# A change to a kernel

A Trainium2 kernel in Tile for eight cores. Each change is traced through the code before it is run; then its result is given, and at the end why.

## The inputs

From the reference program:

~~~python
kernel_name = 'mk_hybrid_d1_jaxref_r8_85cd35'
~~~

The reference program's inputs, by name, type and shape, before any split over the cores:

~~~text
L0_attn_a_x: bfloat16 [2, 2048, 128]
L0_attn_a_Wqkv: bfloat16 [384, 128]
L0_attn_a_Wproj: bfloat16 [128, 128]
L0_attn_a_bproj: bfloat16 [128]
L0_attn_b_W_pe: bfloat16 [8, 62]
L0_attn_b_b_pe: bfloat16 [62]
L0_attn_b_stt_energy: bfloat16 [1, 16, 1, 31]
L0_attn_b_W_fc: bfloat16 [128, 128]
L0_attn_b_gamma: bfloat16 [128]
L0_attn_b_beta: bfloat16 [128]
L0_ffn_ln_gamma: bfloat16 [128]
L0_ffn_ln_beta: bfloat16 [128]
L0_ffn_router_w: bfloat16 [8, 128]
L0_ffn_w12: bfloat16 [8, 1024, 128]
L0_ffn_w3: bfloat16 [8, 128, 512]
~~~

## The kernel

This version passes the check below. Parts that the changes do not touch are left out, as marked.

~~~python
from contextlib import ExitStack, contextmanager
import concourse.bass as bass
from concourse import mybir
from concourse.libnrt import PhysicalAddress, get_dma_mask_from_physical
from concourse.masks import make_identity
from concourse.replica_groups import logical_to_physical_core_id
BF = mybir.dt.bfloat16
F32 = mybir.dt.float32
I32 = mybir.dt.int32
U32 = mybir.dt.uint32
AF = mybir.ActivationFunctionType
ALU = mybir.AluOpType
AX = mybir.AxisListType
ET = mybir.EngineType
ALL = [list(range(8))]
NT = 4
CAP = 1280.0
def input_shard_spec():
    return {
        "L0_attn_a_x": ("core_a", ("core_b", "hbm"), None),
        "L0_ffn_w12": (None, ("core_a", "core_b", "hbm"), None),
        "L0_ffn_w3": (None, ("core_a", "core_b", "hbm"), None),
    }
def kernel(tc, ins, outs):
    nc = tc.nc
    ins = {k: v[:] for k, v in ins.items()}
    V, S, G, T = nc.vector, nc.scalar, nc.gpsimd, nc.tensor
    def flat(ap):
        return ap.rearrange("p a b -> p (a b)")
    @contextmanager
    def after(*engines):
        with ExitStack() as st:
            for e in engines:
                prev = next((i for i in reversed(nc.cur_bb.bb.instructions) if i.engine == e), None)
                if prev is not None:
                    st.enter_context(tc.issue_after(prev))
            yield
    @contextmanager
    def ordered(*engines):
        bb = nc.cur_bb
        last = bb.bb.instructions[-1]
        yield
        assert nc.cur_bb is bb
        traced = bb.bb.instructions
        start = next(k for k in reversed(range(len(traced))) if traced[k] is last) + 1
        prev = {}
        for i in traced[start:]:
            if i.engine in engines:
                if i.engine in prev:
                    tc.add_manual_dep(i, prev[i.engine].name, mybir.DependencyInfo(mybir.DependencyClass.NoSync, mybir.DependencyReason.DATA), reason="ordered")
                prev[i.engine] = i
    def spin(n, ps):
        for _ in range(n):
            T.matmul(ps, ident[:], mask8[:].rearrange("p a b -> p (a b)").unsqueeze(1).broadcast_to([128, 2, 128]), start=True, stop=True, skip_group_check=True)
    def warm(n, bank):
        jk = banks[bank].tile([128, 2, 128], F32, name="jk", tag="bank")
        spin((n + 1) // 2, jk[:])
    STRICT = (ET.PE, ET.DVE, ET.Activation)
# ... lines 59 to 63 left out
    ):
        banks = [psum.enter_context(tc.psum_pool(name=f"bank{i}", bufs=1, reuse_waits="tile")) for i in range(8)]
        class Rot:
            def __init__(self, *idx):
                self.idx, self.k = idx, 0
            def tile(self, shape, dtype, name, tag=None):
                p = banks[self.idx[self.k % len(self.idx)]]
                self.k += 1
                return p.tile(shape, dtype, name=name, tag="bank")
        xb = cp.tile([128, NT, 128], BF, name="xb")
        nc.sync.dma_start(out=xb[:].rearrange("p (a b) c -> p a (b c)", b=2), in_=ins["L0_attn_a_x"].rearrange("o (a p b) c -> p (o a) (b c)", p=128, b=2))
        wq_raw = cp.tile([128, 3, 128], BF, name="wq_raw")
        nc.scalar.dma_start(out=wq_raw[:], in_=ins["L0_attn_a_Wqkv"].rearrange("(j e) c -> e j c", e=128))
        w12_raw = cp.tile([128, 8, 128], BF, name="w12_raw")
        nc.sync.dma_start(out=w12_raw[:], in_=ins["L0_ffn_w12"].rearrange("e f d -> f e d"))
        w3_raw = cp.tile([128, 512], BF, name="w3_raw")
        nc.scalar.dma_start(out=w3_raw[:], in_=ins["L0_ffn_w3"].rearrange("e d f -> (e d) f"))
        wp_raw = cp.tile([128, 128], BF, name="wp_raw")
        nc.sync.dma_start(out=wp_raw[:], in_=ins["L0_attn_a_Wproj"])
        bproj_row = cp.tile([1, 128], BF, name="bproj_row")
        nc.sync.dma_start(out=bproj_row[:], in_=ins["L0_attn_a_bproj"].unsqueeze(0))
        ident = cp.tile([128, 128], BF, name="ident")
        make_identity(nc, ident[:])
        eps = cp.tile([128, 3], F32, name="eps")
        for i, v in enumerate((1e-5, 1e-10, 1e-6)):
            V.memset(eps[:, i : i + 1], v)
        nident = cp.tile([128, 128], BF, name="nident")
        ones = cp.tile([128, 128], BF, name="ones")
        V.memset(ones[:], 1.0)
        maskh = cp.tile([128, 16], BF, name="maskh")
# ... lines 94 to 96 left out
        mask8 = cp.tile([128, 16, 8], BF, name="mask8")
        G.tensor_copy(mask8[:], maskh[:].unsqueeze(2).broadcast_to([128, 16, 8]))
        pid = G.partition_id()
        i8 = cp.tile([128, 8], I32, name="i8")
        G.iota(i8[:], pattern=[[1, 8]], base=0, channel_multiplier=0)
        r8 = cp.tile([128, 8], F32, name="r8")
        G.tensor_copy(r8[:], i8[:])
        i84 = cp.tile([128, 2, 4], I32, name="i84")
        G.iota(i84[:], pattern=[[0, 2], [1, 4]], base=0, channel_multiplier=0)
        q8 = cp.tile([128, 8], F32, name="q8")
        G.tensor_copy(q8[:], flat(i84[:]))
        pidf = cp.tile([128, 1], F32, name="pidf")
        G.tensor_copy(pidf[:], r8[:, bass.ds(pid, 1)])
        qf = cp.tile([128, 1], F32, name="qf")
        G.tensor_copy(qf[:], q8[:, bass.ds(pid, 1)])
        b4f = cp.tile([128, 1], F32, name="b4f")
        G.tensor_tensor(b4f[:], pidf[:], qf[:], ALU.subtract)
        b4e = cp.tile([128, 1], F32, name="b4e")
        G.tensor_scalar(b4e[:], b4f[:], 4.0, None, ALU.add)
        ge4 = cp.tile([128, 8], F32, name="ge4")
        G.tensor_scalar(ge4[:], r8[:], b4f[:], None, ALU.is_ge)
        sel_bt = cp.tile([128, 8], F32, name="sel_bt")
        G.tensor_scalar(sel_bt[:], r8[:], b4e[:], None, ALU.is_lt)
        G.tensor_tensor(sel_bt[:], sel_bt[:], ge4[:], ALU.mult)
        def stat_tiles(nm):
            return (
                op.tile([128, NT, 6], F32, name=nm + "st"),
                op.tile([128, NT, 2], F32, name=nm + "mv"),
                op.tile([128, NT], F32, name=nm + "rs"),
            )
        def stat(s, xt, n):
            V.bn_stats(s[0][:, n, :], xt[:, n, :])
            V.bn_aggr(s[1][:, n, :], s[0][:, n, :])
        def rstd(s, mul, which, a=0, b=NT):
            S.activation(s[2][:, a:b], s[1][:, a:b, 1], AF.Abs_reciprocal_sqrt, bias=eps[:, which : which + 1], scale=mul)
        def preload(func, after):
            d = wp.tile([128, 1], F32, name="dummy")
            S.activation(d[:], after, func)
        def norm(out, xt, s, n, eng=None):
            (eng or V).tensor_scalar(out, xt, s[1][:, n, 0:1], s[2][:, n : n + 1], ALU.subtract, ALU.mult)
        def late_consts(c):
            tri2 = c["tri2"] = cp.tile([128, 2, 256], BF, name="tri2")
            for b in range(2):
                G.affine_select(out=tri2[:, b, :].rearrange("p (u v) -> p u v", u=2), in_=ones[:].unsqueeze(1).broadcast_to([128, 2, 128]), pattern=[[128, 2], [1, 128]], compare_op=ALU.is_ge, fill=0.0, base=-b, channel_multiplier=-2)
            pm1f = cp.tile([128, 1], F32, name="pm1f")
            G.tensor_scalar(pm1f[:], pidf[:], -1.0, None, ALU.add)
            selp = c["selp"] = cp.tile([128, 2, 8], F32, name="selp")
            G.tensor_tensor(selp[:, 0], sel_lt[:], ge4[:], ALU.mult)
# ... lines 145 to 147 left out
            base_s = cp.tile([128, 1], F32, name="base_s")
            G.tensor_scalar(base_s[:], qf[:], 512.0, None, ALU.mult)
            iu = cp.tile([128, 5], I32, name="iu")
            G.iota(iu[:], pattern=[[128, 5]], base=-29, channel_multiplier=1)
            cntf = cp.tile([128, 5], F32, name="cntf")
            G.tensor_scalar(cntf[:], iu[:], base_s[:], None, ALU.add)
            posm = cp.tile([128, 1], F32, name="posm")
            G.tensor_scalar(posm[:], cntf[:, 0:1], 0.5, None, ALU.is_gt)
            G.tensor_scalar(cntf[:, 0:1], cntf[:, 0:1], 1.0, None, ALU.max)
            c["cntf"], c["posm"] = cntf, posm
            c["invc"] = cp.tile([128, 640], F32, name="invc")
            wblk = c["wblk"] = cp.tile([128, 62, 16], BF, name="wblk")
            G.tensor_tensor(wblk[:], wpe_rep[:].unsqueeze(2).broadcast_to([128, 62, 16]), maskh[:].unsqueeze(1).broadcast_to([128, 62, 16]), ALU.mult)
            bpeh = cp.tile([1, 62], BF, name="bpeh")
            G.tensor_copy(bpeh[:, 31:62], bpe_row[:, 31:62])
            G.tensor_scalar(bpeh[:, 0:31], bpe_row[:, 0:31], 0.5, None, ALU.mult)
            c["brow"] = cp.tile([128, 62, 16], BF, name="brow")
            c["bpeh"] = bpeh
            c["sttk"] = cp.tile([128, 31, 16], BF, name="sttk")
            CW = c["CW"] = cp.tile([128, 16, 8, 2, 9], BF, name="CW")
            cwo = c["cwo"] = cp.tile([128, 128], BF, name="cwo")
            G.memset(cwo[:], 1.0)
            band = c["band"] = cp.tile([128, 192], BF, name="band")
            bnd = cp.tile([64, 192], BF, name="bnd")
# ... lines 172 to 175 left out
            c["we"] = [cp.tile([128, 8, 64], BF, name=f"we{n}") for n in range(NT)]
            for n in range(NT):
                G.memset(c["we"][n][:, :, 62:64], 0.0)
            c["oall"] = op.tile([128, 8, 2, 256], BF, name="oall")
            c["cid"] = cp.tile([128, 544, 2], BF, name="cid")
            G.memset(c["cid"][:, 542:544, :], 0.0)
        def late_pieces(c):
            rcn = cp.tile([128, 5], F32, name="rcn")
            dg = c["dg"] = cp.tile([128, 5, 128], F32, name="dg")
            def counts():
                V.reciprocal(rcn[:], c["cntf"][:])
                V.tensor_tensor(rcn[:, 0:1], rcn[:, 0:1], c["posm"][:], ALU.mult)
            def diag(*js):
                def f():
                    for j in js:
                        G.tensor_scalar(dg[:, j, :], identf[:], rcn[:, j : j + 1], None, ALU.mult)
                return f
            def one(i):
                return lambda: G.tensor_scalar(c["CW"][:, :, :, i, 8:9].rearrange("p a b c -> p (a b) c"), c["cwo"][:].unsqueeze(2), par[:, i : i + 1], None, ALU.mult)
            def brow():
                G.tensor_scalar(nident[:], ident[:], -1.0, None, ALU.mult)
                G.memset(c["brow"][:], 0.0)
                G.tensor_copy(c["brow"][0:1], c["bpeh"][:].unsqueeze(2).broadcast_to([1, 62, 16]))
            def sttk():
                G.tensor_copy(c["sttk"][:], stt_hk[:].rearrange("p h k -> p k h"))
            return {11: brow, 12: sttk, 13: counts, 15: diag(0), 17: diag(1), 18: diag(2), 20: diag(3), 22: diag(4), 26: one(0), 28: one(1)}
        rep8 = cp.tile([8, 16, 8], BF, name="rep8")
        G.tensor_copy(rep8[:], ident[0:8, 0:8].unsqueeze(1).broadcast_to([8, 16, 8]))
        wf_raw = cp.tile([128, 128], BF, name="wf_raw")
        rt_raw = cp.tile([8, 128], BF, name="rt_raw")
        lngb_b = cp.tile([128, 2], BF, name="lngb_b")
        wpe8 = cp.tile([8, 62], BF, name="wpe8")
        bpe_row = cp.tile([1, 62], BF, name="bpe_row")
        stt_hk = cp.tile([128, 16, 31], BF, name="stt_hk")
        gb_bc = cp.tile([128, 2, 128], BF, name="gb_bc")
# ... lines 211 to 220 left out
        W12 = cp.tile([128, 8, 8, 128], BF, name="W12")
        W3 = cp.tile([128, 8, 4, 128], BF, name="W3")
        kve = op.tile([128, 8, 9], F32, name="kve")
        x1 = op.tile([128, NT, 128], F32, name="x1")
        s1 = stat_tiles("m1")
        C = {}
        identf = cp.tile([128, 128], F32, name="identf")
        lngb = cp.tile([128, 2], F32, name="lngb")
        ebase = cp.tile([128, 4], F32, name="ebase")
        onesf = cp.tile([128, 128], F32, name="onesf")
        tri_s = cp.tile([128, 128], BF, name="tri_s")
        tri = cp.tile([128, 128], BF, name="tri")
        sel_lt = cp.tile([128, 8], F32, name="sel_lt")
        wpe_rep = cp.tile([128, 62], BF, name="wpe_rep")
        wfcT = cp.tile([128, 128], BF, name="wfcT")
        rtT = cp.tile([128, 8], BF, name="rtT")
        par = cp.tile([128, 2], F32, name="par")
        alt = cp.tile([1, 2, 128], BF, name="alt")
        def pool_consts():
            make_identity(nc, identf[:])
            G.tensor_copy(lngb[:], lngb_b[:])
            G.memset(onesf[:], 1.0)
            G.memset(ebase[:], 2.718281828459045)
            G.affine_select(out=tri[:], in_=ones[:], pattern=[[1, 128]], compare_op=ALU.is_ge, fill=0.0, base=0, channel_multiplier=-1)
            G.affine_select(out=tri_s[:], in_=ones[:], pattern=[[1, 128]], compare_op=ALU.is_ge, fill=0.0, base=-1, channel_multiplier=-1)
            G.tensor_scalar(sel_lt[:], r8[:], pidf[:], None, ALU.is_lt)
        pp0, pp1, pj0, pj1, pt_ = Rot(0, 1), Rot(3, 4), Rot(2), Rot(5), Rot(6, 7)
        if True:
            wqT = cp.tile([128, 3, 128], BF, name="wqT")
            xn = op.tile([128, NT, 128], BF, name="xn")
            xnT = op.tile([128, 512], BF, name="xnT")
            phik = op.tile([128, NT, 128], BF, name="phik")
            vx = op.tile([128, NT, 129], BF, name="vx")
            phiq = op.tile([128, 512], BF, name="phiq")
            w12m = cp.tile([128, 8, 128], BF, name="w12m")
            w3m = cp.tile([128, 4, 128], BF, name="w3m")
            wprojT = cp.tile([128, 128], BF, name="wprojT")
            kvm = op.tile([128, 16, 8], F32, name="kvm")
            kvs = op.tile([128, 9], F32, name="kvs")
            sa = stat_tiles("a")
            def phi_act(ps):
                e = wp.tile([128, 512], BF, name="phie", bufs=3)[:, 0 : ps.shape[1]]
                S.activation(e, ps, AF.Exp)
                return e
            def phi_dve(out, ps, e):
                V.tensor_scalar(e, e, 1.0, None, ALU.min)
                V.scalar_tensor_tensor(out, ps, 0.0, e, ALU.max, ALU.add)
            with ordered(*STRICT):
                preload(AF.Abs_reciprocal_sqrt, eps[:, 0:1])
                pt = pt_.tile([128, 1024], BF, name="pt", tag="t")
# ... lines 271 to 280 left out
                ptx = [pt_.tile([128, 1024], BF, name=f"ptx{i}", tag="t") for i in range(2)]
# ... lines 282 to 286 left out
                kps = [p_.tile([128, 2, 128], F32, name=f"kps{i}", tag="p") for i, p_ in enumerate((pp0, pp1))]
                for n in range(NT):
                    T.matmul(kps[n // 2][:, n % 2, :], xnT[:, 128 * n : 128 * n + 128], wqT[:, 1, :], start=True, stop=True)
                vps = pp0.tile([128, 512], F32, name="vps", tag="p")
# ... lines 291 to 296 left out
                pt12 = pt_.tile([128, 1024], BF, name="pt12", tag="t")
# ... lines 298 to 300 left out
                qps = pp1.tile([128, 512], F32, name="qps", tag="p")
                T.matmul(qps[:], wqT[:, 0, :], xnT[:], start=True, stop=True)
                kvps = pp0.tile([128, 129], F32, name="kvps", tag="p")
# ... lines 304 to 306 left out
                V.tensor_copy(kvs[:, 8:9], kvps[:, 128:129])
                V.tensor_reduce(kvs[:, 0:8], kvm[:].rearrange("p h m -> p m h"), AX.X, ALU.add)
                eq = phi_act(qps[:])
                phi_dve(phiq[:], qps[:], eq)
                pt3 = pt_.tile([128, 1024], BF, name="pt3", tag="t")
# ... lines 312 to 317 left out
                prj = [p_.tile([128, 2, 128], F32, name=f"prj{i}", tag="prj") for i, p_ in enumerate((pj0, pj1))]
# ... lines 319 to 322 left out
                ptw = pt_.tile([128, 1024], BF, name="ptw", tag="t")
# ... lines 324 to 328 left out
                wrp = pp1.tile([128, 64], F32, name="wrp", tag="p")
# ... lines 330 to 339 left out
                def send12(i):
                    cc.remote_dma_broadcast_einops(W12[:, :, 2 * i : 2 * i + 2, :], w12m[:, 2 * i : 2 * i + 2, :], remote_sem=s[i], repeat="R p e f -> S p R e f")
# ... lines 342 to 353 left out
            with ordered(*STRICT):
                kvt = op.tile([128, 8, 9], F32, name="kvt")
                V.tensor_tensor(kvt[:], kve[:], sel_bt[:].unsqueeze(2).broadcast_to([128, 8, 9]), ALU.mult)
                kvsum = op.tile([128, 9], F32, name="kvsum")
                V.tensor_reduce(kvsum[:], kvt[:].rearrange("p r f -> p f r"), AX.X, ALU.add)
                KS = op.tile([128, 128], BF, name="KS")
                V.tensor_scalar(KS[:], flat(mask8[:]), kvsum[:, 8:9], None, ALU.mult)
                warm(14, 6)
                KV = op.tile([128, 16, 8], BF, name="KV")
                V.tensor_tensor(KV[:], kvsum[:, 0:8].unsqueeze(1).broadcast_to([128, 16, 8]), mask8[:], ALU.mult)
                attT = op.tile([128, 512], BF, name="attT")
                dn, oo = [], []
                for i in range(2):
                    d_ = (pp0, pp1)[i].tile([128, 256], F32, name=f"dn{i}", tag="p")
                    T.matmul(d_[:], KS[:], phiq[:, 256 * i : 256 * i + 256], start=True, stop=True)
                    dn.append(d_)
                for i in range(2):
                    o_ = (pp0, pp1)[i].tile([128, 256], F32, name=f"oo{i}", tag="p")
                    T.matmul(o_[:], flat(KV[:]), phiq[:, 256 * i : 256 * i + 256], start=True, stop=True)
                    oo.append(o_)
                warm(18, 6)
                for i in range(2):
                    cs_ = slice(256 * i, 256 * i + 256)
                    dq = wp.tile([128, 256], F32, name="dq")
# ... lines 378 to 391 left out
                xh1 = op.tile([128, NT, 128], F32, name="xh")
                def x1_copy(i):
                    S.copy(x1[:, 2 * i : 2 * i + 2, :], prj[i][:])
                for n in range(NT):
                    norm(xh1[:, n, :], prj[n // 2][:, n % 2, :], s1, n)
        def moe(xh, nm, xin, done, hook=None, first=None, act_half=1, split=False, ahead=2):
            pg, pu, pm = Rot(0, 1, 2), Rot(3, 4, 5), Rot(6, 7)
            items = [(e, c, None) for e in range(7) for c in range(4)]
            items += [(7, (0, 1), 0), (7, (2, 3), 0), (7, (0, 1), 1), (7, (2,), 1), (7, (3,), 1)] if split else [(7, c, None) for c in range(4)]
            N = len(items)
            at = [0.0]
            for it in items:
                at.append(at[-1] + (1.0 if it[2] is None else 0.5 * len(it[1])))
            cols = lambda a: slice(0, 512) if a is None else slice(256 * a, 256 * a + 256)
            tiles = lambda a: range(NT) if a is None else range(2 * a, 2 * a + 2)
            with ordered(*STRICT):
                ptf = [pm.tile([128, 256], F32, name=f"ptf{i}", tag="m") for i in range(2)]
                xT = op.tile([128, 512], BF, name="xT")
                xTb = op.tile([128, 512], F32, name="xTb")
                xlo = op.tile([128, 512], BF, name="xlo")
# ... lines 412 to 415 left out
                def early_mm(ks, half=slice(0, 256)):
                    for k in ks:
                        early[k] = (pg.tile([128, 512], F32, name="g", tag="g"), pu.tile([128, 512], F32, name="u", tag="u"))
                        if not act_half and k == 0:
                            spin(3, early[k][0][:, 256:512].rearrange("p (a b) -> p a b", a=2))
                        for j in range(2):
                            T.matmul(early[k][j][:, half], W12[:, 4 * j + k, 0, :], xT[:, half], start=True, stop=True)
                for i in range(2):
                    half = slice(256 * i, 256 * i + 256)
                    for n in () if act_half else tiles(i):
                        T.transpose(ptf[i][:, 128 * (n % 2) : 128 * (n % 2) + 128], xh[:, n, :], identf[:])
                    if i == 1:
                        S.activation(xT[:, half], ptf[i][:], AF.Identity, bias=lngb[:, 1:2], scale=lngb[:, 0:1])
                    else:
                        V.tensor_scalar(xT[:, half], ptf[i][:], lngb[:, 0:1], lngb[:, 1:2], ALU.mult, ALU.add)
                    if i == 0 and act_half:
                        early_mm(range(ahead))
                    elif i and not act_half:
                        early_mm(range(ahead))
                if first is not None:
                    for i in range(2):
                        first(i)
                for i in range(2):
                    G.tensor_scalar(xTb[:, 256 * i : 256 * i + 256], xT[:, 256 * i : 256 * i + 256], lngb[:, 1:2], None, ALU.subtract)
                hs, ys, finished = {}, {}, []
                gate = op.tile([128, NT, 8], F32, name="gate")
                acc = op.tile([128, NT, 128], F32, name=nm + "acc")
                def ffn1(k):
                    e, c, a = items[k]
                    if a is not None:
                        w = 256 * len(c)
                        g = pg.tile([128, 512], F32, name="g", tag="g")[:, 0:w]
                        u = pu.tile([128, 512], F32, name="u", tag="u")[:, 0:w]
                        for o, b in ((g, 0), (u, 4)):
                            for i, ci in enumerate(c):
                                T.matmul(o[:, 256 * i : 256 * i + 256], W12[:, b + ci, e, :], xT[:, cols(a)], start=True, stop=True)
                        sg = wp.tile([128, 512], BF, name="sg", bufs=4)[:, 0:w]
                        S.activation(sg, g, AF.Silu)
                        hs[k] = sg, u
                        return
                    t = cols(a)
                    w = t.stop - t.start
                    g0, u0 = early.pop(k, (None, None))
                    v = slice(256, 512) if g0 else slice(0, w)
                    t = slice(256, 512) if g0 else t
                    g = (g0 or pg.tile([128, 512], F32, name="g", tag="g"))[:, 0:w]
                    T.matmul(g[:, v], W12[:, c, e, :], xT[:, t], start=True, stop=True)
                    sg = wp.tile([128, 512], BF, name="sg", bufs=4)[:, 0:w]
                    S.activation(sg, g, AF.Silu)
                    u = (u0 or pu.tile([128, 512], F32, name="u", tag="u"))[:, 0:w]
                    T.matmul(u[:, v], W12[:, 4 + c, e, :], xT[:, t], start=True, stop=True)
                    if k == 31 and not split:
                        ub = wp.tile([128, 256], BF, name="ub")
                        S.copy(ub[:], u[:, 256:512])
                        u = u, ub
                    if k in (1, 3, 5, 7):
                        ub = wp.tile([128, 512], BF, name="ub")
                        S.copy(ub[:], u)
                        u = ub[:]
                    hs[k] = sg, u
                def hmul(k):
                    sg, u = hs[k]
                    h = wp.tile([128, 512], BF, name="h", bufs=9)[:, 0 : sg.shape[1]]
                    if k == 31 and not split:
                        V.tensor_tensor(h[:, 0:256], sg[:, 0:256], u[0][:, 0:256], ALU.mult)
                        h1 = wp.tile([128, 256], BF, name="h1", bufs=1)
                        G.tensor_tensor(h1[:], sg[:, 256:512], u[1][:], ALU.mult)
                        hs[k] = h, h1
                        return
                    V.tensor_tensor(h, sg, u, ALU.mult)
                    hs[k] = h
                def ffn2(k):
                    e, c, a = items[k]
                    if a == 1 and c[0] == 0:
                        ys[e] = pu.tile([128, NT, 128], F32, name="yl", tag="u")
                    elif e not in ys:
                        ys[e] = pm.tile([128, NT, 128], F32, name="y", tag="m")
                    y = ys[e]
                    if k == 31 and not split:
                        return
                    h = hs.pop(k)
                    cc_ = (c,) if a is None else c
                    for j, ci in enumerate(cc_):
                        for i, n in enumerate(tiles(a)):
                            T.matmul(y[:, n, :], h[:, 256 * j + 128 * i : 256 * j + 128 * i + 128], W3[:, :, ci, 16 * e : 16 * e + 16], start=(ci == 0 and i == 0), stop=(ci == 3), skip_group_check=True)
                    if cc_[-1] == 3:
                        finished.append((e, a))
                yws = {}
                def evacuate(e, i):
                    y = ys[e]
                    if i == 0 or e not in yws:
                        yws[e] = wp.tile([128, NT, 128], F32, name="yw", bufs=3)
                    for n in (2 * i, 2 * i + 1):
                        S.activation(yws[e][:, n, :], y[:, n, :], AF.Copy, scale=gate[:, n, e : e + 1])
                    if e >= 5:
                        half = slice(2 * i, 2 * i + 2)
                        G.tensor_tensor(acc[:, half, :], yws[e][:, half, :], acc[:, half, :], ALU.add)
                    elif i == 1:
                        G.tensor_tensor(acc[:], yws[e][:], (xin if e == 0 else acc)[:], ALU.add)
                lg = pm.tile([128, NT, 8], F32, name="lg", tag="m")
                cps = pm.tile([128, NT + 1, 8], F32, name="cps", tag="m")
                lgs = op.tile([128, NT, 8], F32, name="lgs")
                srt = op.tile([128, NT, 8], F32, name="srt")
                sri = op.tile([128, NT, 8], U32, name="sri")
                idx = op.tile([128, NT, 2], F32, name="idx")
                oh = op.tile([128, 2, NT, 8], F32, name="oh")
                mask = op.tile([128, NT, 8], BF, name="mask")
                posl = op.tile([128, NT + 1, 8], F32, name="posl")
                cev = op.tile([128, 8, 8], F32, name=nm + "cev")
                d2 = op.tile([128, NT], F32, name="d2")
                sm = op.tile([128, NT], F32, name="sm")
                p12 = op.tile([128, 2, NT], F32, name="p12")
                gw = op.tile([128, 2, NT, 8], F32, name="gw")
                cm = op.tile([128, 8, 8], F32, name="cm")
                pre = op.tile([128, 8], F32, name="pre")
                kept = op.tile([128, NT, 8], F32, name="kept")
                def r_low(i):
                    if True:
                        V.scalar_tensor_tensor(xlo[:, 256 * i : 256 * i + 256], ptf[i][:], lngb[:, 0:1], xTb[:, 256 * i : 256 * i + 256], ALU.mult, ALU.subtract)
                def r_logits(i):
                    for n in (2 * i, 2 * i + 1):
                        T.matmul(lg[:, n, :], xT[:, 128 * n : 128 * n + 128], rtT[:], start=True, stop=False)
                        T.matmul(lg[:, n, :], xlo[:, 128 * n : 128 * n + 128], rtT[:], start=False, stop=True)
                def r_max():
                    V.tensor_scalar(lgs[:], lg[:], -1e4, 1e4, ALU.max, ALU.min)
                    for n in range(NT):
                        V.max(srt[:, n, :], lgs[:, n, :])
                def r_index():
                    for n in range(NT):
                        V.max_index(sri[:, n, :], srt[:, n, :], lgs[:, n, :])
                    G.tensor_copy(idx[:], sri[:, :, 0:2])
                def r_onehot():
                    V.tensor_tensor(
                        oh[:].rearrange("p k n e -> p n k e"),
                        r8[:].unsqueeze(1).unsqueeze(1).broadcast_to([128, NT, 2, 8]),
                        idx[:].unsqueeze(3).broadcast_to([128, NT, 2, 8]),
                        ALU.is_equal,
                    )
                    G.tensor_tensor(mask[:], oh[:, 0], oh[:, 1], ALU.add)
                def r_count():
                    with after(ET.Pool):
                        G.tensor_tensor(d2[:], srt[:, :, 1], srt[:, :, 0], ALU.subtract)
                        G.tensor_tensor(d2[:], ebase[:], d2[:], ALU.pow)
                        G.tensor_scalar(sm[:], d2[:], 1.0, 1e-12, ALU.add, ALU.add)
                    for n in range(NT):
                        T.matmul(cps[:, NT, :], ones[:], mask[:, n, :], start=(n == 0), stop=(n == NT - 1))
                    for n in range(NT):
                        a, b = divmod(n, 2)
                        for m in range(2 * a):
                            T.matmul(cps[:, n, :], ones[:], mask[:, m, :], start=(m == 0), stop=False)
                        T.matmul(cps[:, n, :], (tri if b else tri_s)[:], mask[:, 2 * a, :], start=(a == 0), stop=False)
                        T.matmul(cps[:, n, :], tri_s[:], mask[:, 2 * a + 1, :], start=False, stop=True)
                def r_exchange():
                    V.tensor_copy(posl[:], cps[:])
                    with tc.collective(replica_groups=ALL, shared_outs=[cev[:]], sems=1) as cc:
                        (rsem,) = cc.sems
                        cc.remote_dma_broadcast_einops(cev[:], posl[:, NT, :], remote_sem=rsem, repeat="R p f -> S p R f")
                        cc.wait_inc(rsem, 16, acquire=[cev[:]])
                def r_gate():
                    V.reciprocal(p12[:, 0], sm[:])
                    G.tensor_tensor(p12[:, 1], d2[:], p12[:, 0], ALU.mult)
                    G.tensor_tensor(gw[:], oh[:], p12[:].unsqueeze(3).broadcast_to([128, 2, NT, 8]), ALU.mult)
                    G.tensor_tensor(gate[:], gw[:, 0], gw[:, 1], ALU.add)
                def r_prefix():
                    G.tensor_tensor(cm[:], cev[:], sel_lt[:].unsqueeze(2).broadcast_to([128, 8, 8]), ALU.mult)
                    V.tensor_reduce(pre[:], cm[:].rearrange("p r e -> p e r"), AX.X, ALU.add)
                    V.tensor_scalar(pre[:], pre[:], -1.0, CAP - 0.5, ALU.mult, ALU.add)
                def r_kept():
                    V.tensor_tensor(kept[:], posl[:, 0:NT, :], pre[:].unsqueeze(1).broadcast_to([128, NT, 8]), ALU.is_lt)
                    G.tensor_tensor(gate[:], gate[:], kept[:], ALU.mult)
                steps = {1: [lambda: r_low(0)], 2: [lambda: r_logits(0), lambda: r_low(1)], 3: [lambda: r_logits(1), r_max], 4: [r_index], 5: [r_onehot], 6: [r_count], 7: [r_exchange], 8: [r_gate], 9: [r_prefix], 10: [r_kept]}
                todo, k2, freed = [], 0, {-2: 0, -1: 0}
                for j in range(N + 4):
                    k = at[min(j, N)] + 0.5 * max(0, j - N) * (2 - split)
                    if j < N:
                        ffn1(j)
                    for f in steps.get(j, []):
                        f()
                    if 1 <= j <= N:
                        hmul(j - 1)
                    if j >= 11:
                        for e, a in [f for f in finished]:
                            if e < 6:
                                todo += [(e, 0), (e, 1)]
                            elif e == 6 and split:
                                todo.append((6, 0))
                            elif e == 6 and j >= 32:
                                for n in (0, 1):
                                    V.scalar_tensor_tensor(acc[:, n, :], ys[6][:, n, :], gate[:, n, 6:7], acc[:, n, :], ALU.mult, ALU.add)
                                evacuate(6, 1)
                            elif e == 7:
                                assert not todo or split
                                done(a, ys[7], acc, gate)
                            else:
                                continue
                            finished.remove((e, a))
                        if split and j == N:
                            for n in (2, 3):
                                V.scalar_tensor_tensor(acc[:, n, :], ys[6][:, n, :], gate[:, n, 6:7], acc[:, n, :], ALU.mult, ALU.add)
                        for _ in range(2 if j < 13 else 1):
                            if todo:
                                e, i = todo.pop(0)
                                evacuate(e, i)
                                if i == 1:
                                    freed[e] = k + 2
                    n2 = 0
                    lag = (3 if k < 28 else 1) if split else (3 if k < 28 else 4)
                    while k2 < min(N, j) and at[k2] <= k - lag and (items[k2][0] in ys or freed.get(items[k2][0] - 2, 99) <= k) and (n2 < 2 or k > 29):
                        ffn2(k2)
                        k2 += 1
                        n2 += 1
                    if hook and j in hook:
                        with after(ET.Pool, ET.SP):
                            hook[j]()
                assert k2 == N, k2
                def last(a):
                    for b in range(2):
                        T.matmul(ys[7][:, 2 * a + b, :], hs[31][a][:, 128 * b : 128 * b + 128], W3[:, :, 3, 112:128], start=False, stop=True, skip_group_check=True)
                if not split:
                    done(ys[7], acc, gate, last)
                else:
                    for e, a in finished:
                        assert e == 7
                        done(a, ys[7], acc, gate)
        x2 = op.tile([128, NT, 128], F32, name="x2")
        sb = stat_tiles("b")
        def done1(y, acc, gate, last):
            last(0)
            last(1)
            preload(AF.Abs_reciprocal_sqrt, eps[:, 0:1])
            def add(n):
                V.scalar_tensor_tensor(x2[:, n, :], y[:, n, :], gate[:, n, 7:8], acc[:, n, :], ALU.mult, ALU.add)
            def bn(n):
                V.bn_stats(sb[0][:, n, :], x2[:, n, :])
            def ag(n):
                V.bn_aggr(sb[1][:, n, :], sb[0][:, n, :])
            for f, n in ((add, 0), (add, 1), (bn, 0), (add, 2), (bn, 1), (ag, 0), (add, 3), (ag, 1), (bn, 2), (bn, 3), (ag, 2), (ag, 3)):
                f(n)
                if f is ag and n % 2:
                    rstd(sb, 1.0, 0, n - 1, n + 1)
        moe(xh1, "m1", x1, done1, late_pieces(C), x1_copy)
        x3 = op.tile([128, NT, 128], F32, name="x3")
        s2 = stat_tiles("m2")
        tri2, selp, invc, wblk, brow, sttk, _, CW, band, cid = (C[k] for k in ("tri2", "selp", "invc", "wblk", "brow", "sttk", "par", "CW", "band", "cid"))
        xh2 = op.tile([128, NT, 128], F32, name="xh2")
        dg = C["dg"]
        pg, pu, pt_, pm = Rot(0, 1), Rot(2, 3), Rot(4, 5), Rot(6, 7)
        with ordered(*STRICT):
            ipss = []
            for h_ in range(2):
                ips = pt_.tile([128, 512], F32, name="ips", tag="m")
                w_ = 512 if h_ == 0 else 128
                T.matmul(ips[:, 0:w_], onesf[:], dg[:].rearrange("p a b -> p (a b)")[:, 512 * h_ : 512 * h_ + w_], start=True, stop=True)
                ipss.append(ips)
            for h_ in range(2):
                w_ = 512 if h_ == 0 else 128
                S.copy(invc[:, 512 * h_ : 512 * h_ + w_], ipss[h_][:, 0:w_])
            preload(AF.Tanh, sb[2][:, 2:3])
            warm(8, 0)
            ybh = op.tile([128, NT, 128], BF, name="ybh")
            ybl = op.tile([128, NT, 128], BF, name="ybl")
            yb = op.tile([128, NT, 128], F32, name="yb")
            x2b = op.tile([128, NT, 128], F32, name="x2b")
            cs = pm.tile([128, 512], F32, name="cs", tag="m")
            for n in range(NT):
                norm(ybh[:, n, :], x2[:, n, :], sb, n)
                a, b = divmod(n, 2)
                if n == 2:
                    for m in range(2):
                        T.matmul(cs[:, 256:512], ybh[:, m, :], ones[:].unsqueeze(1).broadcast_to([128, 2, 128]), start=(m == 0), stop=False)
                T.matmul(cs[:, 256 * a : 256 * a + 256], ybh[:, n, :], tri2[:, b, :], start=(n == 0), stop=(b == 1))
            warm(8, 1)
            tail = op.tile([128, 30], F32, name="tail")
            V.tensor_copy(tail[:], cs[:, 482:512])
            te = op.tile([128, 8, 30], F32, name="te")
            with tc.collective(replica_groups=ALL, shared_outs=[te[:]], sems=1) as cc:
                (rsem,) = cc.sems
                cc.remote_dma_broadcast_einops(te[:], tail[:], remote_sem=rsem, repeat="R p f -> S p R f")
                with after(ET.Pool):
                    norm(yb[:, 0, :], x2[:, 0, :], sb, 0, G)
                cc.wait_inc(rsem, 16, acquire=[te[:]])
            gps, dpss, ths, ens = [], [], {}, {}
            def g_mm(n):
                gp = pg.tile([128, 496], F32, name="gp", tag="g")
                T.matmul(gp[:], ones[:], brow[:, 31:62, :].rearrange("p k h -> p (k h)"), start=True, stop=False)
                gps.append(gp)
            def d_mm(n):
                dps = pu.tile([128, 496], F32, name="dps", tag="u")
                T.matmul(dps[:], ones[:], brow[:, 0:31, :].rearrange("p k h -> p (k h)"), start=True, stop=False)
                dpss.append(dps)
            def bias_mm(n):
                g_mm(n)
                d_mm(n)
            eps_ = {}
            def e_stt(n):
                eps_[n] = banks[(7, 6, 4, 5)[n]].tile([128, 31, 16], F32, name="ep", tag="bank")
                T.matmul(eps_[n][:], ident[:], sttk[:], start=True, stop=False, skip_group_check=True)
            bias_mm(0)
            bias_mm(1)
            e_stt(0)
            warm(10, 5)
            jp = op.tile([128, 2, 8], F32, name="jp")
            pre2 = op.tile([128, 2], F32, name="pre2")
            ciT = op.tile([128, 512], BF, name="ciT")
            cih = op.tile([128, 30], BF, name="cih")
            V.tensor_tensor(jp[:], te[:, :, 29].unsqueeze(1).broadcast_to([128, 2, 8]), selp[:], ALU.mult)
            V.tensor_reduce(pre2[:], jp[:], AX.X, ALU.add)
            for n in range(NT):
                V.scalar_tensor_tensor(ciT[:, 128 * n : 128 * n + 128], cs[:, 128 * n : 128 * n + 128], pre2[:, 0:1], invc[:, 30 + 128 * n : 158 + 128 * n], ALU.add, ALU.mult)
            vpid = V.partition_id()
            prev = (vpid + 7) % 8
            V.scalar_tensor_tensor(cih[:], te[:, bass.ds(prev, 1), :].rearrange("p a f -> p (a f)"), pre2[:, 1:2], invc[:, 0:30], ALU.add, ALU.mult)
            cidf = cid[:].rearrange("p u i -> p (u i)")
            def windows_pe(hb):
                pw = banks[6 - hb].tile([128, 8, 128], BF, name="pw", tag="bank")
                for b in range(8):
                    w0 = 64 * (8 * hb + b)
                    T.transpose(pw[:, b, :], cidf[:, w0 : w0 + 128], ident[:])
                return pw
            def windows_act(hb, pw, i, eng):
                pwv = pw[:].rearrange("p b (i q d) -> p b i q d", i=2, q=8)[:, :, i]
                dst = CW[:, 8 * hb : 8 * hb + 8, :, i, 0:8]
                if eng is S:
                    S.activation(dst, pwv, AF.Copy, scale=par[:, i : i + 1])
                else:
                    eng.tensor_scalar(dst, pwv, par[:, i : i + 1], None, ALU.mult)
            cv = op.tile([128, NT, 128], BF, name="cv")
            cvT = op.tile([128, 512], BF, name="cvT")
            vg = op.tile([128, NT, 128], F32, name="vg")
            sc = stat_tiles("c")
            Bts = []
            def gate_mm(n):
                T.matmul(gps[n][:], ciT[:, 128 * n : 128 * n + 128], wblk[:, 31:62, :].rearrange("p k h -> p (k h)"), start=False, stop=True)
            def dyn_mm(n):
                T.matmul(dpss[n][:], ciT[:, 128 * n : 128 * n + 128], wblk[:, 0:31, :].rearrange("p k h -> p (k h)"), start=False, stop=True)
            def e_tanh(n):
                ths[n] = wp.tile([128, 496], BF, name="th")
                S.activation(ths[n][:], gps[n][:], AF.Tanh, scale=0.5)
            def e_mul(n):
                ens[n] = wp.tile([128, 31, 16], BF, name="en", bufs=4)
                V.scalar_tensor_tensor(ens[n][:].rearrange("p k h -> p (k h)"), ths[n][:], 1.0, dpss[n][:], ALU.add, ALU.mult)
            def e_add(n):
                T.matmul(eps_[n][:], ident[:], ens[n][:], start=False, stop=True, skip_group_check=True)
            mxs = {}
            def e_max(n):
                mxs[n] = wp.tile([128, 16], BF, name="mx", bufs=4)
                V.tensor_reduce(mxs[n][:], eps_[n][:].rearrange("p k h -> p h k"), AX.X, ALU.max)
            def e_sub(n):
                T.matmul(eps_[n][:], nident[:], mxs[n][:].unsqueeze(1).broadcast_to([128, 31, 16]), start=False, stop=True, skip_group_check=True)
            def e_exp(n):
                S.activation(wes[n][:, :, 0:62].rearrange("p q j -> p j q"), eps_[n][:].rearrange("p k (i q) -> p (k i) q", i=2), AF.Exp)
            wes, wps, wTs, ats = C["we"], {}, {}, {}
            def w_trans(n):
                wps[n] = banks[n % 2].tile([128, 8, 128], BF, name="wps", tag="bank")
                for q in range(4):
                    T.transpose(wps[n][:, q, :], wes[n][:, 2 * q : 2 * q + 2, :].rearrange("p q j -> p (q j)"), ident[:])
            def w_copy(n, eng):
                if n % 2 == 0:
                    wTs[n // 2] = wp.tile([128, 2, 4, 128], BF, name="wT")
                (eng.copy if eng is S else eng.tensor_copy)(wTs[n // 2][:, n % 2], wps[n][:, 0:4, :])
            shs = {}
            def w_shift(a, hf):
                wv = wTs[a][:].rearrange("p n c (b t) -> p t (n c) b", t=32)
                for r in range(2):
                    shs[a, hf, r] = banks[(2, 3, 7, 4)[2 * hf + r]].tile([128, 16, 8, 4], F32, name="sh", tag="bank")
                for k in range(16):
                    t = 16 * hf + k
                    for r in range(2):
                        rows = slice(64 * r, 64 * r + 64)
                        T.matmul(shs[a, hf, r][:, k], band[rows, 62 - 2 * t : 190 - 2 * t], wv[rows, t], start=True, stop=True, tile_position=(64 * r, 0), skip_group_check=True)
            def w_at(a, hf, r, eng):
                if a not in ats:
                    ats[a] = wp.tile([128, 2, 4, 2, 4, 32], BF, name="at")
                dst = ats[a][:, :, :, r, :, 16 * hf : 16 * hf + 16].rearrange("p n c b t -> p (n c) b t")
                (eng.copy if eng is S else eng.tensor_copy)(dst, shs[a, hf, r][:].rearrange("p t c b -> p c b t"))
            gate_mm(0)
            dyn_mm(0)
# ... lines 793 to 853 left out
            G.tensor_tensor(ybl[:], yb[:], ybh[:], ALU.subtract)
            G.tensor_tensor(x2b[:], x2[:], gb_bc[:, 1:2, :].broadcast_to([128, NT, 128]), ALU.add)
            fcs, pos, ptcs = {}, {}, {}
            def c_res(a):
                fc = banks[a].tile([128, 2, 128], F32, name="fc", tag="bank")
                for y in (ybh, ybl):
                    T.matmul(fc[:], ident[:], y[:, a : a + 2, :], start=(y is ybh), stop=False, skip_group_check=True)
                for n in (a, a + 1):
                    fcs[n] = fc[:, n - a, :]
            def c_conv(n, w=0):
                at = ats[n // 2][:, n % 2].rearrange("p c r b t -> p (c r) b t")
                bank = banks[(6, 6, 5, 6)[n]].tile([128, 512], F32, name="po", tag="bank")
                pos[n] = po = bank[:, 0:144].rearrange("p (q i m) -> p q i m", q=8, i=2)
                spin(w, bank[:, 256:512].rearrange("p (a b) -> p a b", a=2))
                for q in range(8):
                    for b in range(4):
                        T.matmul(po[32 * b : 32 * b + 32, q].rearrange("p i m -> p (i m)"), at[:, q, b, :], CW[:, 4 * n + b, q].rearrange("p i m -> p (i m)"), start=True, stop=True, tile_position=(0, 32 * b))
            def c_norm(n):
                po = pos[n]
                rc = wp.tile([128, 8, 2], F32, name="rc")
                V.reciprocal(rc[:], po[:, :, :, 8])
                V.tensor_tensor(cv[:, n, :].rearrange("p (i q d) -> p q i d", i=2, q=8), po[:, :, :, 0:8], rc[:].unsqueeze(3).broadcast_to([128, 8, 2, 8]), ALU.mult)
            def c_ft(n, w=0):
                ptcs[n] = banks[1].tile([128, 1024], BF, name="ptc", tag="bank")
                for _ in range(w):
                    T.transpose(ptcs[n][:, 512:640], ident[:], ident[:])
                T.transpose(ptcs[n][:, 0:128], cv[:, n, :], ident[:])
                S.copy(cvT[:, 128 * n : 128 * n + 128], ptcs[n][:, 0:128])
            def c_fm(n):
                a, b = divmod(n, 2)
                T.matmul(fcs[n], cvT[:, 256 * a + b : 256 * a + 256 : 2], wfcT[:], start=False, stop=True, skip_group_check=True)
            def c_stat(a):
                for n in (a, a + 1):
                    V.bn_stats(sc[0][:, n, :], fcs[n])
                for n in (a, a + 1):
                    V.bn_aggr(sc[1][:, n, :], sc[0][:, n, :])
            def c_rs(a):
                rstd(sc, 1.0, 2, a, a + 2)
            def c_vg(*ns):
                for n in ns:
                    V.scalar_tensor_tensor(vg[:, n, :], fcs[n], sc[1][:, n, 0:1], gb_bc[:, 0, :], ALU.subtract, ALU.mult)
            def c_x3_pool(a):
                ns = slice(a, a + 2)
                G.tensor_tensor(vg[:, ns, :], vg[:, ns, :], sc[2][:, ns].unsqueeze(2).broadcast_to([128, 2, 128]), ALU.mult)
                G.tensor_tensor(x3[:, ns, :], vg[:, ns, :], x2b[:, ns, :], ALU.add)
            def c_x3(a):
                for n in (a, a + 1):
                    V.scalar_tensor_tensor(x3[:, n, :], vg[:, n, :], sc[2][:, n : n + 1], x2b[:, n, :], ALU.mult, ALU.add)
            def c_x3s(a):
                for n in (a, a + 1):
                    V.bn_stats(s2[0][:, n, :], x3[:, n, :])
                for n in (a, a + 1):
                    V.bn_aggr(s2[1][:, n, :], s2[0][:, n, :])
                rstd(s2, 1.0 + 1e-5, 1, a, a + 2)
            nb = op.tile([128, 2], F32, name="nb")
            def c_xh_act():
                V.scalar_tensor_tensor(nb[:], s2[1][:, 0:2, 0], -1.0, s2[2][:, 0:2], ALU.mult, ALU.mult)
                for n in range(2):
                    S.activation(xh2[:, n, :], x3[:, n, :], AF.Identity, bias=nb[:, n : n + 1], scale=s2[2][:, n : n + 1])
            def c_xh(a):
                for n in (a, a + 1):
                    norm(xh2[:, n, :], x3[:, n, :], s2, n)
# ... lines 916 to 954 left out
        ob = op.tile([128, NT, 128], BF, name="ob")
        def done2(a, y, acc, gate):
            for n in (2 * a, 2 * a + 1):
                V.scalar_tensor_tensor(ob[:, n, :], y[:, n, :], gate[:, n, 7:8], acc[:, n, :], ALU.mult, ALU.add)
        moe(xh2, "m2", x3, done2, act_half=0, split=True, ahead=3)
        oall = C["oall"]
        of = outs[0][:].rearrange("b (r a p e) c -> p (b r) a (e c)", r=4, a=2, e=2)
        with tc.collective(replica_groups=ALL, shared_outs=[oall[:]], sems=4) as cc:
            for arm in tc.SwitchCoreId([ET.Pool, ET.SP]):
# ... lines 964 to 966 left out
                def addr(r):
                    return PhysicalAddress.from_phys(logical_to_physical_core_id(base + r, node), node_id=node)
                def mask(r):
                    return get_dma_mask_from_physical(addr(r).phys, addr(0).phys)
                root = addr(0)
                for a in range(2 if rank else 0):
                    cc.remote_dma(oall[:, rank, a], ob[:, 2 * a : 2 * a + 2, :].rearrange("p b c -> p (b c)"), remote_sem=cc.sems[2 * a + rank // 4], pid=root.pnc, routing_id=root.rid, dma_engine_mask=mask(rank))
                if rank == 0:
# ... lines 975 to 983 left out
~~~

## The check

Each version is built for the chip and then run in the instruction-level simulator with its race detector on. The run must end, and the outputs must be finite and agree with the reference within bounds. A version can fail by a data race, a semaphore race, a deadlock, NaN or inf, wrong values, a read of memory that it has not written, or a refusal by the build. The simulator fills memory that was never written with NaN and refuses most reads of bytes that still belong to an earlier tile. Tile gives a tile its slot at its first write; tiles of one tag take their slots in the order in which the code first writes them, while other ready work may be reordered; a deadlock over slots is found when the kernel is built.

## Change 1, to the kernel above

~~~diff
--- before.py
+++ after.py
@@ -585,7 +585,7 @@
                     G.tensor_tensor(gate[:], gate[:], kept[:], ALU.mult)
                 steps = {1: [lambda: r_low(0)], 2: [lambda: r_logits(0), lambda: r_low(1)], 3: [lambda: r_logits(1), r_max], 4: [r_index], 5: [r_onehot], 6: [r_count], 7: [r_exchange], 8: [r_gate], 9: [r_prefix], 10: [r_kept]}
                 todo, k2, freed = [], 0, {-2: 0, -1: 0}
-                for j in range(N + 4):
+                for j in range(N - 3 if split else N + 4):
                     k = at[min(j, N)] + 0.5 * max(0, j - N) * (2 - split)
                     if j < N:
                         ffn1(j)
@@ -597,21 +597,13 @@
                         for e, a in [f for f in finished]:
                             if e < 6:
                                 todo += [(e, 0), (e, 1)]
-                            elif e == 6 and split:
-                                todo.append((6, 0))
                             elif e == 6 and j >= 32:
                                 for n in (0, 1):
                                     V.scalar_tensor_tensor(acc[:, n, :], ys[6][:, n, :], gate[:, n, 6:7], acc[:, n, :], ALU.mult, ALU.add)
                                 evacuate(6, 1)
-                            elif e == 7:
-                                assert not todo or split
-                                done(a, ys[7], acc, gate)
                             else:
                                 continue
                             finished.remove((e, a))
-                        if split and j == N:
-                            for n in (2, 3):
-                                V.scalar_tensor_tensor(acc[:, n, :], ys[6][:, n, :], gate[:, n, 6:7], acc[:, n, :], ALU.mult, ALU.add)
                         for _ in range(2 if j < 13 else 1):
                             if todo:
                                 e, i = todo.pop(0)
@@ -627,16 +619,33 @@
                     if hook and j in hook:
                         with after(ET.Pool, ET.SP):
                             hook[j]()
+                if split:
+                    assert k2 == N - 5 and not finished[1:], (k2, finished)
+                    def acc6(n):
+                        V.scalar_tensor_tensor(acc[:, n, :], ys[6][:, n, :], gate[:, n, 6:7], acc[:, n, :], ALU.mult, ALU.add)
+                    ffn1(N - 3)
+                    acc6(0)
+                    hmul(N - 4)
+                    for e, i in todo:
+                        evacuate(e, i)
+                    ffn1(N - 2)
+                    acc6(1)
+                    hmul(N - 3)
+                    ffn1(N - 1)
+                    ffn2(N - 5)
+                    hmul(N - 2)
+                    hmul(N - 1)
+                    evacuate(6, 1)
+                    for k2 in range(N - 4, N):
+                        ffn2(k2)
+                    for a in range(2):
+                        done(a, ys[7], acc, gate)
+                    return
                 assert k2 == N, k2
                 def last(a):
                     for b in range(2):
                         T.matmul(ys[7][:, 2 * a + b, :], hs[31][a][:, 128 * b : 128 * b + 128], W3[:, :, 3, 112:128], start=False, stop=True, skip_group_check=True)
-                if not split:
-                    done(ys[7], acc, gate, last)
-                else:
-                    for e, a in finished:
-                        assert e == 7
-                        done(a, ys[7], acc, gate)
+                done(ys[7], acc, gate, last)
         x2 = op.tile([128, NT, 128], F32, name="x2")
         sb = stat_tiles("b")
         def done1(y, acc, gate, last):
~~~

### Trace

1. Hunks in diff order.
 - `for j in range(N - 3 if split else N + 4)`: shortens the scheduling loop for `split` only.
 - The branches `e == 6 and split`, `e == 7` (with `done(a, ys[7], acc, gate)`) and `split and j == N` go. They touched `ys[6]`, `ys[7]`, `acc`, `todo`.
 - A new straight tail for `split`: an assert, `acc6`, `ffn1`/`hmul` for the last items, `evacuate(6, 1)`, five `ffn2` calls, then two `done` calls. It touches banks 0-2 (`pg`), 3-5 (`pu`), 6-7 (`pm`), and tiles `sg`, `h`, `yw` and `acc`.
 - The final `if not split / else` becomes a plain `done(ys[7], acc, gate, last)`.
 No semaphore line changes.

2. The non-split call. N = 32 and the range is still 36. Could the removed `e == 7` branch have served it? For k = 31, `ffn2` returns at `if k == 31 and not split: return`, before `finished.append`. Items 28-30 have c of 0-2, so `cc_[-1] == 3` is false. Thus (7, None) never enters `finished`, and the first layer is unaltered.

3. The split call: is `assert k2 == N - 5 and not finished[1:]` met? N = 28 + 5 = 33, with `at` = 0..31, 31.5, 32. So the loop runs j = 0..29, and the demand is k2 = 28. First trips: with lag 3, j = 3 runs `ffn2(0)` and j = 10 runs `ffn2(7)`. Item 8 needs `freed[0]`.
 - j = 11 evacuates expert 0 twice, freed[0] = 13. j = 12 gives freed[1] = 14.
 - j = 13 runs 8, 9; j = 14 runs 10, 11; j = 15 runs 12. The lag bound then holds the pace at one each.
 - freed[2] = 18 (evacuated j = 15, 16); j = 19 runs 16. freed[3] = 22; j = 23 runs 20. freed[4] = 26.
 - j = 26 runs 23. j = 27 evacuates (5, 0) and runs 24. j = 28 has lag 1, evacuates (5, 1) so freed[5] = 30, and runs 25, 26.
 - j = 29 runs 27. Item 28 satisfies at[28] = 28 <= 28, but 7 is not in `ys` and freed[5] = 30 > 29.
 So k2 = 28, `finished` is [(6, None)] and `todo` is empty. The assert holds.

4. Do all items still pass through `ffn1` and `hmul` once? The loop does `ffn1(0..29)` and `hmul(0..28)`. The tail does `ffn1` of 30, 31, 32 and `hmul` of 29, 30, 31, 32. `ffn2` gets 28, then 29..32. `hmul(29)` precedes `ffn2(29)`, and `hmul(28)` ran at j = 29. Nothing is missing or doubled.

5. Slots: could the new order deadlock? `pu` rotates over banks 3, 4, 5, so u_k is in bank 3 + k % 3.
 - `ffn1(30)` writes bank 3, last held by u27, read by `hmul(27)` at j = 28.
 - `ffn1(31)` writes bank 4, u28, read by `hmul(28)` at j = 29.
 - `ffn1(32)` writes bank 5, u29, read by `hmul(29)`, traced earlier in the tail.
 - The g banks are freed by `S.activation(sg, g, AF.Silu)` of three items earlier.
 - `yl`, the 34th `pu` tile (index 33), takes bank 3 after u30, read by `hmul(30)`, also traced earlier.
 `sg` has 4 slots: sg32 follows sg28, consumed by `hmul(28)`. `h` has 9: h32 follows h23, consumed by `ffn2(23)`. The `pm` tiles alternate 6, 7: ys7 takes bank 7 after ys5, whose evacuation was traced at j = 28. Every wait points to an earlier instruction in the traced order, so no cycle is found among PE, DVE and ACT, which `ordered(*STRICT)` keeps in that order.

6. The `acc` chain for expert 6. `acc6(0)` and `acc6(1)` are VectorE with one PSUM tensor input, `ys[6]`; `acc` is in SBUF, so the limit of one PSUM tensor input is respected. Tiles 2 and 3 go through `evacuate(6, 1)`: `e not in yws` makes a new `yw`, ACT writes n = 2, 3 and Pool adds `acc[:, 2:4]` from SBUF. Each of the four tiles gets expert 6 once. The Pool additions of expert 5 are earlier accesses of the same tile, so Tile's tracked dependencies order them.

7. The early `return` lies inside `with ordered(*STRICT)`. The context's exit still runs on a normal return, so the ordering edges are added. `done2` takes (a, y, acc, gate), matching the call.

8. What is `ys[7]` when `done` reads it? Trace `ffn2`:
 - `ffn2(28)`: item (7, (0, 1), 0); 7 is not in `ys`, so `ys[7]` becomes `pm.tile(... name="y")` in bank 7. It writes n = 0, 1.
 - `ffn2(29)`: item (7, (2, 3), 0); the same y, n = 0, 1, finishing the first half.
 - `ffn2(30)`: item (7, (0, 1), 1); `if a == 1 and c[0] == 0:` is true, so `ys[e] = pu.tile([128, NT, 128], F32, name="yl", tag="u")` rebinds `ys[7]` to bank 3.
 - `ffn2(31)` and `ffn2(32)` continue on yl.
 For a = 1, `tiles(a)` is range(2, 4), so the only writes to yl are `y[:, 2, :]` and `y[:, 3, :]`, columns 256-511 of the bank.

9. Now the reads. `for a in range(2): done(a, ys[7], acc, gate)` runs after all five. `done(0, yl)` executes `V.scalar_tensor_tensor(ob[:, n, :], y[:, n, :], gate[:, n, 7:8], ...)` for n = 0, 1, hence yl columns 0-255. Does any instruction write those through yl? The `start` matmul of item 30 names only n = 2; as the Trainium skill says of PSUM, the first matmul of a group clears only the written-bits over its bank, and unwritten bytes keep old data. Those bytes were last written as u30: `ffn1(30)` has w = 512, so its u filled all 512 columns. They belong to an earlier tile.

10. Did the removed code read the right tile? In the old loop, j = 30 runs 28 and 29 (freed[5] = 30), putting (7, 0) in `finished`. At j = 31 `done(0, ys[7])` was called while `ys[7]` was still y, before that trip's `ffn2(30)` rebound it. The new tail moves that read past the rebinding, so the finished first half in bank 7 is never read.

11. `done(1, yl)` reads n = 2, 3, which items 30-32 wrote; that half is sound.

12. Weighing. The assert, the slots and the expert-6 sums close. The read in step 9 occurs on every schedule: the name `ys[7]` is resolved in Python while tracing, and yl columns 0-255 have no writer under that tile. Wrong values for output tiles 0 and 1 would follow were the read permitted, but the simulator refuses bytes still belonging to u30 first. No build-time cycle was found ahead of it. The forecast is a refused read of another tile's data in `done(0, ...)`.

Verdict before the run: it reads memory that it has not written, or goes out of bounds (chance of passing: 3 in 100).

### Result

The version read memory that it had not written, or went out of bounds.

~~~text
concourse.bass_interp.WorkerFailure: Worker process crashed during simulation: 1 (exit code 1), 2 (exit code 1), 3 (exit code 1), 4 (exit code 1), 5 (exit code 1), 6 (exit code 1), 7 (exit code 1), 8 (exit code 1)
Worker 1 raised RuntimeError: Attempt to read data for psum tensor yl_2176 (id: 220) accessed memory that's potentially conflicting with
- u_2134 (line 72, id: 214)
(The other workers' errors are in this exception's `raised`, and on stderr.)
~~~

## Trying a fix

Steps 8 to 10 found it: `yl_2176` is the tile that `done(0, ys[7], acc, gate)` reads after `ffn2(30)` rebinds `ys[7]`, and `u_2134` is likely u30 of bank 3. The repair must trace `done(0, ...)` after `ffn2(29)` and before `ffn2(30)`.

~~~diff
--- before.py
+++ after.py
@@ -637,8 +637,9 @@
                     hmul(N - 1)
                     evacuate(6, 1)
-                    for k2 in range(N - 4, N):
+                    ffn2(N - 4)
+                    done(0, ys[7], acc, gate)
+                    for k2 in range(N - 3, N):
                         ffn2(k2)
-                    for a in range(2):
-                        done(a, ys[7], acc, gate)
+                    done(1, ys[7], acc, gate)
                     return
                 assert k2 == N, k2
~~~

`done(0, ...)` now resolves `ys[7]` to y in bank 7, whose tiles 0 and 1 `ffn2(28)` and `ffn2(29)` complete; `done(1, ...)` still reads yl's tiles 2 and 3. Both `acc6` calls and `evacuate(6, 1)` are traced earlier, so `acc` is complete. Only VectorE reads move, with no new tile or slot wait. The remaining risk is a fault in the reordered tail that the refused read hid, which steps 3 to 6 make small. Chance of passing: 94 in 100.

The patched version passed the check.

The run confirms that `done(0, ...)` traced between `ffn2(29)` and `ffn2(30)` passes; the patched version was not run on a chip. The patch cures the fault and keeps the straight tail, giving up only the grouping of both `done` calls at its end. A key of its own for `yl` in `ffn2`, which `done(1, ...)` would then look up, could serve too, so "must" in the try is too strong. "Only VectorE reads move" is too narrow: the `ob` writes move with them.

## Why change 1 failed

The deciding rule comes from the message and from the check: the simulator refuses most reads of bytes that still belong to an earlier tile, this VectorE read among them. The lines were protected before the change by the place of the call. `done` ran inside the loop as soon as `finished` held (7, 0), one trip after `ffn2(29)` and before that trip's `ffn2(30)`.

A chip would be harmed too (not run): `ob` tiles 0 and 1 would be built from leftover `u` values. The PSUM page of the Trainium skill says that `first_mm` clears bits, not data.

The trace in hindsight. The forecast was right. Steps 8 to 10 decided it, and they hold. The recount agrees: k2 = 28 after j = 29, freed[5] = 30, `yl` in bank 3 after u30. The failing run settles that the assert held and that no slot cycle stopped the build, as steps 3 and 5 found. The pass of the patched version shows no second fault in the tail behind the refused read. The message does not say which item's u it is; u30 stays the trace's count.

To carry over. When consumer calls are moved out of a scheduling loop to after it, check whether a dictionary entry they look up is rebound in between, as `ys[7]` is by `ffn2`, and which columns of the new tile are written.
